# A change to a kernel

A Trainium2 kernel in raw Bass. Each change is traced through the code before it is run; then its result is given, and at the end why.

## The inputs

From the reference program:

~~~python
kernel_name = 'mk_xattn_ffn_d1_seqx_r4_cf50e4'
~~~

The reference program's inputs, by name, type and shape:

~~~text
x: float32 [2, 1024, 256]
ctx_1024: float32 [2, 77, 256]
mask_1xSxS2_ff0: float32 [1, 1024, 77]
L0_xattn_kernel_q: float32 [256, 256]
L0_xattn_bias_q: float32 [256]
L0_xattn_kernel_k: float32 [256, 256]
L0_xattn_bias_k: float32 [256]
L0_xattn_kernel_v: float32 [256, 256]
L0_xattn_bias_v: float32 [256]
L0_ffn_gate_w: float32 [256, 32]
L0_ffn_shared_gate_w: float32 [256, 512]
L0_ffn_shared_up_w: float32 [256, 512]
L0_ffn_shared_down_w: float32 [512, 256]
L0_ffn_routed_gate_w: float32 [32, 256, 512]
L0_ffn_routed_up_w: float32 [32, 256, 512]
L0_ffn_routed_down_w: float32 [32, 512, 256]
~~~

## The kernel

This version passes the check below.

~~~python
from contextlib import ExitStack
import concourse.bass as bass
from concourse import mybir
ALU = mybir.AluOpType
ACT = mybir.ActivationFunctionType
AX = mybir.AxisListType
F32 = mybir.dt.float32
BF16 = mybir.dt.bfloat16
I32 = mybir.dt.int32
U32 = mybir.dt.uint32
P = 128
def build_cross_attention_moe(nc, x, ctx_in, mask, wq, bq, wk, bk, wv, bv, gate_w,
                              sh_gate_w, sh_up_w, sh_down_w, ex_gate_w, ex_up_w, ex_down_w, out):
    B, S, D = x.shape
    KV = ctx_in.shape[1]
    NE = gate_w.shape[1]
    FF = sh_gate_w.shape[1]
    T = B * S
    NT = T // P
    NTB = S // P
    NU = NT // 2
    KD = D // P
    KF = FF // P
    GT = 512
    QUADS = 4
    LW = P // QUADS
    MAX_CHUNKS = NE + (T - NE) // LW
    STORE = 16
    SLOTS = (MAX_CHUNKS + STORE - 1) // STORE * STORE
    HALVES = 2
    DH = D // HALVES
    HR = P // HALVES
    RING = 6
    ROUNDS = NE // RING
    REST = NE % RING
    SORTED_RING = 4
    EPS = 1e-5
    SCALE = float(D) ** -0.5
    LOG_LW = LW.bit_length() - 1
    assert D == 256 and KD == 2 and GT == 4 * P and REST > 0 and FF == 512
    assert SLOTS < P
    x_t = x.rearrange("b s d -> (b s) d").rearrange("(i p) d -> p i d", p=P)
    out_t = out.rearrange("b s d -> (b s) d").rearrange("(i p) d -> p i d", p=P)
    sorted_rows = nc.dram_tensor("sorted_rows", [T, D], F32, kind="Internal").ap()
    sorted_t = sorted_rows.rearrange("(i p) d -> p i d", p=P)
    slot_rows = nc.dram_tensor("slot_rows", [SLOTS * LW, D], F32, kind="Internal").ap()
    slot_c = slot_rows.rearrange("(c t) (a d) -> c a t d", t=LW, a=HALVES)
    with ExitStack() as st:
        def sb(name, shape, dt=F32):
            return st.enter_context(nc.sbuf_tensor(name, shape, dt))
        def sem(name):
            return st.enter_context(nc.semaphore(name))
        bank = [st.enter_context(nc.psum_tensor(f"bank{i}", [P, 512], F32)) for i in range(8)]
        ident = sb("ident", [P, P])
        before = sb("before", [P, P], BF16)
        ones_bf = sb("ones_bf", [P, P], BF16)
        ones_row = sb("ones_row", [1, 2 * P])
        ones_scan = sb("ones_scan", [P, NE * NT])
        iota_row = sb("iota_row", [P, P])
        iota_p = sb("iota_p", [P, 1])
        power = sb("power", [P, NT])
        zeros = sb("zeros", [P, 1, D])
        h_place = sb("h_place", [P, 2 * KF * GT])
        taken = [0]
        def carve(parts, *shape):
            n = 1
            for s_ in shape:
                n *= s_
            a = taken[0]
            taken[0] += n
            assert taken[0] <= 2 * KF * GT
            view = h_place[0:parts, a:a + n]
            if len(shape) == 2:
                view = view.rearrange("p (a b) -> p a b", a=shape[0])
            return view
        h_s = h_place[:].rearrange("p (g m t) -> p g m t", g=2, m=KF)
        wq_sb = carve(P, KD, D)
        wk_sb = carve(P, KD, D)
        wv_sb = carve(P, KD, D)
        ctx_sb = carve(KV, B, D)
        ctxT = carve(P, KD, B * KV)
        wqT = carve(P, KD, D)
        kT = carve(P, KD, B * KV)
        bq_wide = carve(P, KD, P)
        mask_sb = carve(P, NTB, KV)
        bq_row = sb("bq_row", [1, D])
        bk_row = sb("bk_row", [1, D])
        bv_row = sb("bv_row", [1, D])
        v_sb = sb("v_sb", [KV, B, D])
        qk = sb("qk", [P, KD, B * KV])
        bias_k = sb("bias_k", [P, B * KV])
        LATE_WORDS = SLOTS * DH
        late = sb("late", [P, LATE_WORDS])
        late_taken = [0]
        def until_routed(parts, *shape):
            n = 1
            for s_ in shape:
                n *= s_
            a = late_taken[0]
            late_taken[0] += n
            assert late_taken[0] <= LATE_WORDS
            return late[0:parts, a:a + n]
        y_halves = late[:, 0:SLOTS * DH].rearrange("p (c d) -> p c d", c=SLOTS)
        y_all = y_halves[0:HR]
        xnT_first = until_routed(P, 3, KD, GT).rearrange("p (g k t) -> p g k t", g=3, k=KD)
        pair_flat = until_routed(P, 2, 2, KD, P)
        pairT = pair_flat.rearrange("p (a b c d) -> p a b c d", a=2, b=2, c=KD)
        sorted_own = until_routed(P, 4, D).rearrange("p (a d) -> p a d", a=4)
        mask_flat = until_routed(P, B, NTB, KV)
        mask_b = mask_flat.rearrange("p (b i k) -> p b i k", b=B, i=NTB)
        never_early = late[0:HR, late_taken[0]:]
        x1 = sb("x1", [P, NT, D])
        xs_flat = sb("xs_flat", [P, KD * (T + LW)])
        xn = xs_flat[:, 0:NT * D].rearrange("p (i d) -> p i d", i=NT)
        xsT = xs_flat[:].rearrange("p (k t) -> p k t", k=KD)
        tot_first = pair_flat.rearrange("p (w e i) -> p w e i", w=2, e=NE)
        tot, first = tot_first[:, 0], tot_first[:, 1]
        probs = sb("probs", [P, 6, KV])
        pT = sb("pT", [KV, 2, 2, P])
        stats1 = sb("stats1", [P, NT, 6])
        stats2 = sb("stats2", [P, NT, 6])
        mv1 = sb("mv1", [P, NT, 2])
        mv2 = sb("mv2", [P, NT, 2])
        var1 = sb("var1", [P, NT])
        var2 = sb("var2", [P, NT])
        rstd1 = sb("rstd1", [P, NT])
        shift1 = sb("shift1", [P, NT])
        rstd2 = sb("rstd2", [P, NT])
        nmax = sb("nmax", [P, NT])
        psum_p = sb("psum_p", [P, NT])
        rsum = sb("rsum", [P, NT])
        xnT_last = sb("xnT_last", [P, KD, GT])
        def xnT_of(g):
            return xnT_last if g == 3 else xnT_first[:, g]
        gate_sb = sb("gate_sb", [P, KD, NE])
        top8 = sb("top8", [P, NT, 8])
        idx8 = sb("idx8", [P, NT, 8], U32)
        half_tanh = sb("half_tanh", [P, NT])
        score = sb("score", [P, NT])
        expert_f = sb("expert_f", [P, NT])
        onehot = sb("onehot", [P, NT, NE], BF16)
        place = mask_flat[:, 0:NT * NE].rearrange("p (i e) -> p i e", i=NT)
        pos_f = sb("pos_f", [P, NT])
        pos = sb("pos", [P, NT], I32)
        count_f = sb("count_f", [P, NE])
        chunk_i = sb("chunk_i", [P, NE], I32)
        chunk_f = sb("chunk_f", [P, NE])
        chunk_cum = sb("chunk_cum", [P, NE])
        adjust = sb("adjust", [P, NE])
        padding = sb("padding", [P, NE])
        slot_f = sb("slot_f", [P, NT])
        slot_i = sb("slot_i", [P, NT], I32)
        done_before = sb("done_before", [P, NE])
        begin_f = sb("begin_f", [P, 1])
        begin = sb("begin", [1, P], I32)
        turn_first = sb("turn_first", [1, NE], I32)
        turn_end = sb("turn_end", [1, NE], I32)
        block_n = sb("block_n", [1, 1], I32)
        chunk_end = sb("chunk_end", [1, NE], I32)
        shg = sb("shg", [P, KD, FF])
        shu = sb("shu", [P, KD, FF])
        shd = sb("shd", [P, KF, D])
        ring_gu = sb("ring_gu", [P, RING, 2, KD, FF])
        ring_d = sb("ring_d", [P, RING, KF, D])
        taken[0] = 0
        g_silu = carve(P, P)
        h_r = carve(P, P)
        hT = carve(P, P)
        x_c = sb("x_c", [P, KD, LW])
        y_t = xn
        sorted_pair = [sorted_own[:, 0:2], sorted_own[:, 2:4]] + [
            pair_flat[:, 2 * D * b:2 * D * (b + 1)].rearrange("p (t d) -> p t d", t=2) for b in (0, 1)]
        x_in = [sem(f"x_in{g}") for g in range(4)]
        ctx_q_in = sem("ctx_q_in")
        k_bias_in = sem("k_bias_in")
        v_in = sem("v_in")
        mask_in = sem("mask_in")
        gate_in = sem("gate_in")
        shared_in = sem("shared_in")
        gu_in = [sem(f"gu_in{s}") for s in range(RING)]
        d_in = [sem(f"d_in{s}") for s in range(RING)]
        zeros_out = sem("zeros_out")
        scattered = sem("scattered")
        sorted_in = [sem(f"sorted_in{g}") for g in range(SORTED_RING)]
        y_stored = sem("y_stored")
        y_in = [sem(f"y_in{u}") for u in range(NU)]
        out_done = sem("out_done")
        pool_step = sem("pool_step")
        dve_step = sem("dve_step")
        consts = sem("consts")
        prep_pe = sem("prep_pe")
        prep_act = sem("prep_act")
        prep_dve = sem("prep_dve")
        ln1_stats = sem("ln1_stats")
        rstd1_ready = sem("rstd1_ready")
        xn_ready = sem("xn_ready")
        normT_done = sem("normT_done")
        pairT_ready = sem("pairT_ready")
        logits_ready = sem("logits_ready")
        scores_ready = sem("scores_ready")
        probs_ready = sem("probs_ready")
        probsT_done = sem("probsT_done")
        pT_ready = sem("pT_ready")
        av_ready = sem("av_ready")
        x1_ready = sem("x1_ready")
        ln2_stats = sem("ln2_stats")
        rstd2_ready = sem("rstd2_ready")
        xn2_ready = sem("xn2_ready")
        norm2T_done = sem("norm2T_done")
        xnT_ready = sem("xnT_ready")
        gate_ready = sem("gate_ready")
        top_ready = sem("top_ready")
        tanh_ready = sem("tanh_ready")
        score_ready = sem("score_ready")
        xs_ready = sem("xs_ready")
        onehot_ready = sem("onehot_ready")
        ranks_ready = sem("ranks_ready")
        pos_ready = sem("pos_ready")
        slot_ready = sem("slot_ready")
        begin_done = sem("begin_done")
        sortedT_done = sem("sortedT_done")
        xsT_ready = sem("xsT_ready")
        table_ready = sem("table_ready")
        sh_gu = sem("sh_gu")
        sh_tanh = sem("sh_tanh")
        sh_h = sem("sh_h")
        sh_down = sem("sh_down")
        residual_ready = sem("residual_ready")
        x1_part = sem("x1_part")
        x0_part = sem("x0_part")
        x0_used = sem("x0_used")
        begin_ready = sem("begin_ready")
        y_taken = sem("y_taken")
        g_done = sem("g_done")
        u_done = sem("u_done")
        silu_done = sem("silu_done")
        h_ready = sem("h_ready")
        hT_ready = sem("hT_ready")
        down_done = sem("down_done")
        y_ready = sem("y_ready")
        sum_ready = sem("sum_ready")
        pool_waited = sem("pool_waited")
        PARTS = "p (t n) -> p t n"
        FLAT = "p a b -> p (a b)"
        FREE1 = 1
        FREE2 = 2
        EARLY_PARTS = {t: t - 7 for t in range(7, NU + 6)}
        LATE = len(EARLY_PARTS)
        def shared_banks(n):
            if n == 3 * KF:
                return bank[4], bank[5]
            return (bank[6], bank[7]) if n < 2 * KF or n % 2 else (bank[2], bank[3])
        def chunk_count(eng):
            return eng.value_load(chunk_end[0:1, NE - 1:NE], min_val=NE, max_val=MAX_CHUNKS)
        def block_count(eng):
            return eng.value_load(block_n[0:1, 0:1], min_val=(NE - 1) // STORE, max_val=(MAX_CHUNKS - 1) // STORE)
        block = st.enter_context(nc.Block())
        @block.sync
        def _(sp):
            def load_gate_up(e, s):
                sp.dma_start(ring_gu[:, s, 0], ex_gate_w[bass.ds(e, 1)].rearrange("a (k p) f -> p (a k) f", p=P)).then_inc(gu_in[s], 16)
                sp.dma_start(ring_gu[:, s, 1], ex_up_w[bass.ds(e, 1)].rearrange("a (k p) f -> p (a k) f", p=P)).then_inc(gu_in[s], 16)
            def load_down(e, s):
                sp.dma_start(ring_d[:, s], ex_down_w[bass.ds(e, 1)].rearrange("a (m p) d -> p (a m) d", p=P)).then_inc(d_in[s], 16)
            def load_rows(dst, src, done):
                sp.dma_start(dst, src.rearrange("(k p) d -> p k d", p=P)).then_inc(done, 16)
            def load_bias(dst, src, done):
                sp.dma_start(dst[:], src.rearrange("(a d) -> a d", a=1)).then_inc(done, 16)
            sp.dma_start(ctx_sb, ctx_in.rearrange("b k d -> k b d")).then_inc(ctx_q_in, 16)
            load_rows(wq_sb, wq, ctx_q_in)
            load_rows(wk_sb, wk, k_bias_in)
            load_bias(bk_row, bk, k_bias_in)
            load_bias(bq_row, bq, k_bias_in)
            sp.dma_start(x1[:, 0:4], x_t[:, 0:4]).then_inc(x_in[0], 16)
            load_rows(wv_sb, wv, v_in)
            load_bias(bv_row, bv, v_in)
            sp.dma_start(mask_sb, mask[0].rearrange("(i p) k -> p i k", p=P)).then_inc(mask_in, 16)
            for g in range(1, 4):
                sp.dma_start(x1[:, 4 * g:4 * g + 4], x_t[:, 4 * g:4 * g + 4]).then_inc(x_in[g], 16)
            sp.dma_start(gate_sb[:], gate_w.rearrange("(k p) e -> p k e", p=P)).then_inc(gate_in, 16)
            sp.dma_start(shg[:], sh_gate_w.rearrange("(k p) f -> p k f", p=P)).then_inc(shared_in, 16)
            sp.dma_start(shu[:], sh_up_w.rearrange("(k p) f -> p k f", p=P)).then_inc(shared_in, 16)
            sp.dma_start(shd[:], sh_down_w.rearrange("(m p) d -> p m d", p=P)).then_inc(shared_in, 16)
            for s in range(RING):
                load_gate_up(s, s)
                load_down(s, s)
            sp.wait_ge(consts, 9)
            sp.dma_start(slot_rows[NE * LW:].rearrange("(p r) d -> p r d", p=P),
                         zeros[:].to_broadcast([P, (SLOTS - NE) * LW // P, D])).then_inc(zeros_out, 16)
            sp.wait_ge(scattered, 16 * NT)
            sp.wait_ge(slot_ready, 2)
            for u in range(NU):
                b = u % SORTED_RING
                if u >= SORTED_RING:
                    sp.wait_ge(sortedT_done, u - SORTED_RING + 1)
                sp.dma_start(sorted_pair[b], sorted_t[:, 2 * u:2 * u + 2]).then_inc(sorted_in[b], 16)
            sp.wait_ge(table_ready, 3)
            def refill(e, s):
                end = sp.value_load(chunk_end[0:1, bass.ds(e, 1)], min_val=1, max_val=MAX_CHUNKS)
                sp.wait_ge(u_done, end + FREE1)
                load_gate_up(e + RING, s)
                sp.wait_ge(down_done, end)
                load_down(e + RING, s)
            with sp.Fori(0, ROUNDS - 1) as it:
                for s in range(RING):
                    refill(RING * it + s, s)
            for s in range(REST):
                refill(RING * (ROUNDS - 1) + s, s)
            for u in range(NU):
                sp.wait_ge(sum_ready, u + 1)
                sp.dma_start(out_t[:, 2 * u:2 * u + 2], x1[:, 2 * u:2 * u + 2]).then_inc(out_done, 16)
            sp.wait_ge(out_done, 16 * NU)
        @block.gpsimd
        def _(pool):
            steps = [0]
            def step(ins):
                steps[0] += 1
                ins.then_inc(pool_step, 1)
                pool.wait_ge(pool_step, steps[0])
            g_ = nc.gpsimd
            step(g_.memset(ident[:], 0.0))
            g_.affine_select(out=ident[:], in_=ident[:], compare_op=ALU.not_equal, fill=1.0, base=0,
                             pattern=[[-1, P]], channel_multiplier=1).then_inc(consts, 1)
            g_.memset(ones_row[:], 1.0).then_inc(consts, 1)
            g_.memset(power[:], -0.5).then_inc(consts, 1)
            g_.memset(zeros[:], 0.0).then_inc(consts, 1)
            pool.wait_ge(consts, 4)
            def rstd_1(g):
                a = 4 * g
                pool.wait_ge(ln1_stats, 4 * g + 4)
                step(g_.tensor_scalar(var1[:, a:a + 4], mv1[:, a:a + 4, 1], EPS, None, ALU.add))
                step(g_.tensor_tensor(rstd1[:, a:a + 4], var1[:, a:a + 4], power[:, 0:4], ALU.pow))
                step(g_.tensor_tensor(shift1[:, a:a + 4], mv1[:, a:a + 4, 0], rstd1[:, a:a + 4], ALU.mult))
                g_.tensor_scalar(shift1[:, a:a + 4], shift1[:, a:a + 4], -1.0, None, ALU.mult).then_inc(rstd1_ready, 1)
            rstd_1(0)
            rstd_1(1)
            g_.memset(ones_bf[:], 1.0).then_inc(consts, 1)
            step(g_.memset(before[:], 0.0))
            g_.affine_select(out=before[:], in_=before[:], compare_op=ALU.is_ge, fill=1.0, base=0,
                             pattern=[[-1, P]], channel_multiplier=1).then_inc(consts, 1)
            g_.iota(iota_row[:], pattern=[[1, P]], base=0, channel_multiplier=0,
                    allow_small_or_imprecise_dtypes=True).then_inc(consts, 1)
            g_.iota(iota_p[:], pattern=[[0, 1]], base=0, channel_multiplier=1,
                    allow_small_or_imprecise_dtypes=True).then_inc(consts, 1)
            g_.memset(ones_scan[:], 1.0).then_inc(consts, 1)
            rstd_1(2)
            rstd_1(3)
            def rstd_2(u):
                a = 2 * u
                pool.wait_ge(ln2_stats, 2 * u + 2)
                step(g_.tensor_scalar(var2[:, a:a + 2], mv2[:, a:a + 2, 1], EPS, None, ALU.add))
                g_.tensor_tensor(rstd2[:, a:a + 2], var2[:, a:a + 2], power[:, 0:2], ALU.pow).then_inc(rstd2_ready, 1)
            def scores(u):
                a = 2 * u
                pool.wait_ge(tanh_ready, u + 1)
                g_.tensor_scalar(score[:, a:a + 2], half_tanh[:, a:a + 2], 0.5, 0.5, ALU.mult, ALU.add).then_inc(score_ready, 1)
            for t in range(4, NU + 7):
                if 0 <= t - 4 < NU:
                    rstd_2(t - 4)
                if 0 <= t - 7 < NU:
                    scores(t - 7)
            pool.wait_ge(xs_ready, NT)
            pool.wait_ge(pos_ready, 1)
            for i in range(NT):
                g_.indirect_dma_start(
                    out=sorted_rows, out_offset=bass.IndirectOffsetOnAxis(ap=pos[:, i:i + 1], axis=0),
                    in_=xn[:, i, :], in_offset=None).then_inc(scattered, 16)
            pool.wait_ge(scattered, 16 * NT)
            g_.memset(xsT[:, :, T:T + LW], 0.0).then_inc(xsT_ready, 1)
            pool.wait_ge(table_ready, 3)
            g_.memset(never_early, 0.0)
            pool.wait_ge(begin_ready, 1)
            pool.wait_ge(xsT_ready, NU + 1)
            n_chunks = chunk_count(pool)
            blocks = block_count(pool)
            with pool.Fori(0, n_chunks) as c:
                col = pool.value_load(begin[0:1, bass.ds(c, 1)], min_val=0, max_val=T)
                pool.wait_ge(x0_used, c + FREE1)
                g_.tensor_copy(x_c[:, 0], xsT[:, 0, bass.ds(col, LW)]).then_inc(x0_part, 1)
                pool.wait_ge(u_done, c + FREE1)
                g_.tensor_copy(x_c[:, 1], xsT[:, 1, bass.ds(col, LW)]).then_inc(x1_part, 1)
            pool.wait_ge(y_stored, HALVES * 16 * (blocks + 1))
            pool.sem_inc(pool_waited, 1)
            for i in range(NT):
                g_.indirect_dma_start(
                    out=y_t[:, i, :], out_offset=None, in_=slot_rows,
                    in_offset=bass.IndirectOffsetOnAxis(ap=slot_i[:, i:i + 1], axis=0)).then_inc(y_in[i // 2], 16)
        @block.vector
        def _(dve):
            v = nc.vector
            steps = [0]
            def step(ins):
                steps[0] += 1
                ins.then_inc(dve_step, 1)
                dve.wait_ge(dve_step, steps[0])
            def layer_stats(u, stats, mv, done):
                a = 2 * u
                steps[0] += 1
                v.bn_stats(stats[:, a], x1[:, a]).then_inc(dve_step, 1)
                step(v.bn_stats(stats[:, a + 1], x1[:, a + 1]))
                for i in (a, a + 1):
                    v.bn_aggr(mv[:, i], stats[:, i]).then_inc(done, 1)
            def stage_mask(u):
                a = 2 * u
                dve.wait_ge(logits_ready, u + 1)
                c = 2 * (u % 3)
                if u >= 3:
                    dve.wait_ge(probsT_done, u - 2)
                step(v.tensor_tensor(probs[:, c:c + 2], bank[1][:, 0:2 * KV].rearrange(PARTS, t=2),
                                     mask_b[:, a // NTB, a % NTB:a % NTB + 2], ALU.add))
                v.tensor_reduce(nmax[:, a:a + 2], probs[:, c:c + 2], AX.X, ALU.max, negate=True).then_inc(scores_ready, 1)
            def stage_x1(u):
                a = 2 * u
                dve.wait_ge(probs_ready, 2 * u + 2)
                step(v.reciprocal(rsum[:, a:a + 2], psum_p[:, a:a + 2]))
                dve.wait_ge(av_ready, u + 1)
                dve.wait_ge(xn_ready, 2 * u + 2)
                for j in (0, 1):
                    v.scalar_tensor_tensor(out=x1[:, a + j], in0=bank[3][:, j * D:(j + 1) * D],
                                           scalar=rsum[:, a + j:a + j + 1], in1=x1[:, a + j],
                                           op0=ALU.mult, op1=ALU.add).then_inc(x1_ready, 1)
                dve.wait_ge(x1_ready, 2 * u + 2)
                layer_stats(u, stats2, mv2, ln2_stats)
            def stage_xn2(u):
                a = 2 * u
                dve.wait_ge(rstd2_ready, u + 1)
                dve.wait_ge(normT_done, u + 1)
                for i in (a, a + 1):
                    v.tensor_scalar(xn[:, i], x1[:, i], mv2[:, i, 0:1], rstd2[:, i:i + 1],
                                    ALU.subtract, ALU.mult).then_inc(xn2_ready, 1)
            def stage_top(u):
                a = 2 * u
                dve.wait_ge(gate_ready, u + 1)
                for j in (0, 1):
                    g = bank[5][:, j * NE:(j + 1) * NE]
                    step(v.max(top8[:, a + j], g))
                    v.max_index(idx8[:, a + j], top8[:, a + j], g).then_inc(top_ready, 1)
            def shared_h(n):
                h = h_s[:, n // KF % 2, n % KF]
                g, u = shared_banks(n)
                dve.wait_ge(sh_tanh, n + 1)
                step(v.scalar_tensor_tensor(out=h, in0=h, scalar=1.0, in1=g[:], op0=ALU.add, op1=ALU.mult))
                v.scalar_tensor_tensor(out=h, in0=h, scalar=0.5, in1=u[:], op0=ALU.mult, op1=ALU.mult).then_inc(sh_h, 1)
            def shared_residual(w):
                dve.wait_ge(sh_down, w + 1)
                rows = x1[:, 2 * w:2 * w + 2]
                v.tensor_tensor(rows, bank[4 + w % 2][:].rearrange(PARTS, t=2), rows, ALU.add).then_inc(residual_ready, 1)
            dve.wait_ge(prep_pe, 1)
            v.tensor_copy(ctxT.rearrange("p k n -> p (k n)"), bank[6][:, 0:KD * B * KV]).then_inc(prep_dve, 1)
            for u in (0, 1):
                dve.wait_ge(x_in[0], 16)
                layer_stats(u, stats1, mv1, ln1_stats)
            dve.wait_ge(prep_pe, 4)
            v.tensor_copy(kT.rearrange("p k n -> p (k n)"), bank[5][:, 0:KD * B * KV]).then_inc(prep_dve, 1)
            dve.wait_ge(prep_pe, 5)
            step(v.tensor_scalar(bias_k[:], bank[1][:, 0:B * KV], SCALE, None, ALU.mult))
            dve.wait_ge(mask_in, 16)
            for b in range(B):
                v.tensor_tensor(mask_b[:, b], mask_sb,
                                bias_k[:, b * KV:(b + 1) * KV].rearrange("p (a k) -> p a k", a=1).to_broadcast([P, NTB, KV]),
                                ALU.add).then_inc(prep_dve, 1)
            for u in range(2, 4):
                dve.wait_ge(x_in[u // 2], 16)
                layer_stats(u, stats1, mv1, ln1_stats)
            dve.wait_ge(prep_dve, 4)
            for t in range(2, NU + 7):
                if 0 <= t - 4 < NU:
                    stage_x1(t - 4)
                if 0 <= t - 6 < NU:
                    stage_top(t - 6)
                if 0 <= t - 2 < NU:
                    stage_mask(t - 2)
                if t in (2, 3):
                    for u in (2 * t, 2 * t + 1):
                        dve.wait_ge(x_in[u // 2], 16)
                        layer_stats(u, stats1, mv1, ln1_stats)
                if 0 <= t - 4 < NU:
                    stage_xn2(t - 4)
                if t in EARLY_PARTS and EARLY_PARTS[t] < LATE - 1:
                    shared_h(EARLY_PARTS[t])
            dve.wait_ge(top_ready, NT)
            dve.wait_ge(consts, 9)
            step(v.tensor_copy(expert_f[:], idx8[:, :, 0]))
            v.tensor_tensor(onehot[:], iota_row[:, 0:NE].rearrange("p (a e) -> p a e", a=1).to_broadcast([P, NT, NE]),
                            expert_f[:].rearrange("p (i a) -> p i a", a=1).to_broadcast([P, NT, NE]),
                            ALU.is_equal).then_inc(onehot_ready, 1)
            shared_h(LATE - 1)
            dve.wait_ge(onehot_ready, 1)
            dve.wait_ge(ranks_ready, 1)
            step(v.tensor_copy(tot, bank[1][:].rearrange("p (i e) -> p e i", e=NE)))
            step(v.tensor_tensor_scan(first.rearrange(FLAT), ones_scan[:], tot.rearrange(FLAT), 0.0,
                                      ALU.mult, ALU.add))
            step(v.tensor_tensor(first, first, tot, ALU.subtract))
            step(v.tensor_tensor(place, bank[0][:].rearrange("p (i e) -> p i e", e=NE),
                                 first.rearrange("p e i -> p i e"), ALU.add))
            step(v.tensor_tensor(place, place, onehot[:], ALU.mult))
            step(v.tensor_reduce(pos_f[:], place, AX.X, ALU.add))
            v.tensor_copy(pos[:], pos_f[:]).then_inc(pos_ready, 1)
            step(v.tensor_reduce(count_f[:], tot, AX.X, ALU.add))
            step(v.tensor_scalar(chunk_f[:], count_f[:], 1.0, LW - 1.0, ALU.max, ALU.add))
            step(v.tensor_copy(chunk_i[:], chunk_f[:]))
            step(v.tensor_scalar(chunk_i[:], chunk_i[:], LOG_LW, None, ALU.arith_shift_right))
            step(v.tensor_copy(chunk_f[:], chunk_i[:]))
            steps[0] += 1
            v.tensor_tensor_scan(chunk_cum[:], ones_scan[:, 0:NE], chunk_f[:], 0.0, ALU.mult, ALU.add).then_inc(dve_step, 1)
            step(v.scalar_tensor_tensor(out=padding[:], in0=chunk_f[:], scalar=float(LW), in1=count_f[:],
                                        op0=ALU.mult, op1=ALU.subtract))
            step(v.tensor_tensor_scan(adjust[:], ones_scan[:, 0:NE], padding[:], 0.0, ALU.mult, ALU.add))
            step(v.tensor_tensor(adjust[:], adjust[:], padding[:], ALU.subtract))
            step(v.tensor_tensor(place, onehot[:],
                                 adjust[:].rearrange("p (a e) -> p a e", a=1).to_broadcast([P, NT, NE]), ALU.mult))
            step(v.tensor_reduce(slot_f[:], place, AX.X, ALU.add))
            step(v.tensor_tensor(slot_f[:], slot_f[:], pos_f[:], ALU.add))
            v.tensor_copy(slot_i[:], slot_f[:]).then_inc(slot_ready, 1)
            step(v.tensor_scalar(done_before[:], chunk_cum[:], iota_p[:], None, ALU.is_le))
            step(v.tensor_tensor(done_before[:], done_before[:], padding[:], ALU.mult))
            step(v.tensor_reduce(begin_f[:], done_before[:], AX.X, ALU.add))
            v.scalar_tensor_tensor(out=begin_f[:], in0=iota_p[:], scalar=float(LW), in1=begin_f[:],
                                   op0=ALU.mult, op1=ALU.subtract).then_inc(slot_ready, 1)
            step(v.tensor_scalar(block_n[:], chunk_cum[0:1, NE - 1:NE], -1.0, None, ALU.add))
            step(v.tensor_scalar(block_n[:], block_n[:], STORE.bit_length() - 1, None, ALU.arith_shift_right))
            v.tensor_copy(chunk_end[:], chunk_cum[0:1]).then_inc(table_ready, 1)
            v.tensor_scalar(turn_end[:], chunk_cum[0:1], 1.0, None, ALU.add).then_inc(table_ready, 1)
            v.scalar_tensor_tensor(out=turn_first[:], in0=chunk_cum[0:1], scalar=1.0, in1=chunk_f[0:1],
                                   op0=ALU.add, op1=ALU.subtract).then_inc(table_ready, 1)
            shared_residual(0)
            shared_residual(1)
            for n in range(LATE, 3 * KF):
                shared_h(n)
            for w in range(2, NU - 2):
                shared_residual(w)
            dve.wait_ge(begin_done, 1)
            v.tensor_scalar(begin[:], bank[1][0:1, 0:P], float(T), None, ALU.min).then_inc(begin_ready, 1)
            def gated(c):
                dve.wait_ge(silu_done, c + 1 + FREE1)
                dve.wait_ge(u_done, c + 1 + FREE1)
                dve.wait_ge(hT_ready, c + FREE1)
                v.tensor_tensor(h_r, g_silu, bank[1][:, 0:P], ALU.mult).then_inc(h_ready, 1)
            def turn_h(c):
                dve.wait_ge(h_ready, c + 1 + FREE1)
                v.transpose(hT, h_r).then_inc(hT_ready, 1)
            def sum_y(c):
                dve.wait_ge(y_taken, c + 1 + FREE2)
                sums = y_all[:, bass.ds(c, 1)].rearrange("p c d -> p (c d)")
                other = y_halves[HR:P, bass.ds(c, 1)].rearrange("p c d -> p (c d)")
                v.tensor_tensor(sums, other, sums, ALU.add).then_inc(y_ready, 1)
            n_chunks = chunk_count(dve)
            shared_h(3 * KF)
            gated(0)
            turn_h(0)
            gated(1)
            dve.wait_ge(down_done, 1)
            turn_h(1)
            with dve.Fori(2, n_chunks) as c:
                gated(c)
                dve.wait_ge(down_done, c)
                turn_h(c)
                sum_y(c - 2)
            sum_y(n_chunks - 2)
            sum_y(n_chunks - 1)
            for n in range(3 * KF + 1, 4 * KF):
                shared_h(n)
            for u in range(NU):
                if u >= NU - 2:
                    shared_residual(u)
                    dve.wait_ge(residual_ready, u + 1)
                dve.wait_ge(y_in[u], 32)
                v.tensor_tensor(x1[:, 2 * u:2 * u + 2], x1[:, 2 * u:2 * u + 2], y_t[:, 2 * u:2 * u + 2], ALU.add).then_inc(sum_ready, 1)
        @block.scalar
        def _(act):
            a_ = nc.scalar
            act.wait_ge(prep_pe, 2)
            a_.copy(wqT.rearrange("p k n -> p (k n)"), bank[7][:]).then_inc(prep_act, 1)
            act.wait_ge(prep_pe, 3)
            a_.copy(bq_wide.rearrange("p k n -> p (k n)"), bank[4][:, 0:KD * P]).then_inc(prep_act, 1)
            def normalise(u):
                act.wait_ge(rstd1_ready, u // 2 + 1)
                for i in (0, 1):
                    n = 2 * u + i
                    a_.activation(xn[:, n], x1[:, n], ACT.Identity, bias=shift1[:, n:n + 1],
                                  scale=rstd1[:, n:n + 1]).then_inc(xn_ready, 1)
            def keep_normT(u):
                act.wait_ge(normT_done, u + 1)
                if u >= 2:
                    act.wait_ge(logits_ready, u - 1)
                a_.copy(pairT[:, u % 2].rearrange("p j k c -> p (j k c)"), bank[0][:]).then_inc(pairT_ready, 1)
            def exponentials(u):
                act.wait_ge(scores_ready, u + 1)
                for i in (2 * u, 2 * u + 1):
                    p_i = probs[:, 2 * (u % 3) + i % 2]
                    a_.activation(p_i, p_i, ACT.Exp, bias=nmax[:, i:i + 1],
                                  accum_out=psum_p[:, i:i + 1]).then_inc(probs_ready, 1)
            def keep_probsT(u):
                act.wait_ge(probsT_done, u + 1)
                if u >= 2:
                    act.wait_ge(av_ready, u - 1)
                a_.copy(pT[:, u % 2].rearrange("p j c -> p (j c)"), bank[2][0:KV, 0:2 * P]).then_inc(pT_ready, 1)
            def keep_norm2T(u):
                act.wait_ge(norm2T_done, u + 1)
                a_.copy(xnT_of(u // 2)[:, :, 2 * P * (u % 2):2 * P * (u % 2 + 1)].rearrange("p k (j c) -> p j k c", j=2),
                        bank[4][:].rearrange("p (j k c) -> p j k c", j=2, k=KD)).then_inc(xnT_ready, 1)
            def top_tanh(u):
                act.wait_ge(top_ready, 2 * u + 2)
                a_.activation(half_tanh[:, 2 * u:2 * u + 2], top8[:, 2 * u:2 * u + 2, 0], ACT.Tanh,
                              scale=0.5).then_inc(tanh_ready, 1)
            act.wait_ge(prep_pe, 6)
            a_.mul(qk[:].rearrange("p k n -> p (k n)"), bank[2][:, 0:KD * B * KV], SCALE).then_inc(prep_act, 1)
            normalise(0)
            act.wait_ge(prep_pe, 7)
            a_.copy(v_sb[:].rearrange("p k n -> p (k n)"), bank[3][0:KV, 0:B * D]).then_inc(prep_act, 1)
            def scaled(u):
                act.wait_ge(score_ready, u + 1)
                act.wait_ge(norm2T_done, u + 1)
                for n in (2 * u, 2 * u + 1):
                    a_.activation(xn[:, n], xn[:, n], ACT.Copy, scale=score[:, n:n + 1]).then_inc(xs_ready, 1)
            def shared_tanh(n):
                act.wait_ge(sh_gu, n + 1)
                if n % KF == 0 and n >= 2 * KF:
                    act.wait_ge(sh_down, 2 * (n // KF - 2) + 2)
                a_.activation(h_s[:, n // KF % 2, n % KF], shared_banks(n)[0][:], ACT.Tanh, scale=0.5).then_inc(sh_tanh, 1)
            for t in range(1, NU + 8):
                if 0 <= t - 3 < NU:
                    exponentials(t - 3)
                if 0 <= t - 5 < NU:
                    keep_norm2T(t - 5)
                if 0 <= t - 3 < NU:
                    keep_probsT(t - 3)
                if 0 <= t - 1 < NU:
                    keep_normT(t - 1)
                if t < NU:
                    normalise(t)
                if 0 <= t - 8 < NU:
                    scaled(t - 8)
                if 0 <= t - 7 < NU:
                    top_tanh(t - 7)
                if t in EARLY_PARTS:
                    shared_tanh(EARLY_PARTS[t])
            for n in range(LATE, 3 * KF):
                shared_tanh(n)
            act.wait_ge(xsT_ready, 1)
            for u in range(NU):
                act.wait_ge(sortedT_done, u + 1)
                a_.copy(xsT[:, :, 2 * P * u:2 * P * (u + 1)].rearrange("p k (j c) -> p j k c", j=2),
                        bank[6 + u % 2][:].rearrange("p (j k c) -> p j k c", j=2, k=KD)).then_inc(xsT_ready, 1)
            def silu(c):
                act.wait_ge(g_done, c + 1)
                act.wait_ge(h_ready, c + FREE1)
                a_.activation(g_silu, bank[0][:, 0:P], ACT.Silu).then_inc(silu_done, 1)
            def take_y(c):
                act.wait_ge(down_done, c + 1)
                a_.copy(y_halves[:, bass.ds(c, 1)].rearrange("p c d -> p (c d)"), bank[2][:, 0:DH]).then_inc(y_taken, 1)
            def store_y(b, a):
                act.dma_start(slot_c[bass.ds(STORE * b, STORE), a].rearrange("c t d -> t c d"),
                              y_all[a * LW:(a + 1) * LW, bass.ds(STORE * b, STORE)]).then_inc(y_stored, 16)
            act.wait_ge(table_ready, 3)
            n_chunks = chunk_count(act)
            blocks = block_count(act)
            shared_tanh(3 * KF)
            act.wait_ge(zeros_out, 16)
            for j in range(STORE):
                silu(j)
                if j:
                    take_y(j - 1)
            with act.Fori(1, blocks) as b:
                for j in range(STORE):
                    silu(STORE * b + j)
                    take_y(STORE * b + j - 1)
                    if j == 3:
                        act.wait_ge(y_ready, STORE * b)
                    if j in (3, 8):
                        store_y(b - 1, j // 8)
            with act.Fori(STORE * blocks, n_chunks) as c:
                silu(c)
                take_y(c - 1)
            take_y(n_chunks - 1)
            act.wait_ge(y_ready, STORE * blocks)
            for a in range(HALVES):
                store_y(blocks - 1, a)
            act.wait_ge(y_ready, n_chunks)
            for a in range(HALVES):
                store_y(blocks, a)
            for n in range(3 * KF + 1, 4 * KF):
                shared_tanh(n)
        @block.tensor
        def _(pe):
            te = nc.tensor
            for credit in (y_taken, y_taken, silu_done, h_ready, hT_ready, x0_used, u_done):
                pe.sem_inc(credit, FREE1)
            pe.wait_ge(consts, 3)
            pe.wait_ge(ctx_q_in, 16 * 2)
            for k in range(KD):
                for b in range(B):
                    c = (k * B + b) * KV
                    ins = te.transpose(bank[6][:, c:c + KV], ctx_sb[:, b, k * P:(k + 1) * P], ident[0:KV, 0:KV])
            ins.then_inc(prep_pe, 1)
            for dk in range(KD):
                for ik in range(KD):
                    ins = te.transpose(bank[7][:, dk * D + ik * P:dk * D + (ik + 1) * P],
                                       wq_sb[:, ik, dk * P:(dk + 1) * P], ident[:])
            ins.then_inc(prep_pe, 1)
            pe.wait_ge(k_bias_in, 16 * 3)
            for dk in range(KD):
                ins = te.matmul(bank[4][:, dk * P:(dk + 1) * P], bq_row[:, dk * P:(dk + 1) * P],
                                ones_row[:, 0:P], start=True, stop=True)
            ins.then_inc(prep_pe, 1)
            pe.wait_ge(prep_dve, 1)
            for dk in range(KD):
                o = bank[5][:, dk * B * KV:(dk + 1) * B * KV]
                for ik in range(KD):
                    te.matmul(o, wk_sb[:, ik, dk * P:(dk + 1) * P], ctxT[:, ik], start=(ik == 0), stop=False)
                ins = te.matmul(o, bk_row[:, dk * P:(dk + 1) * P], ones_row[:, 0:B * KV], start=False, stop=True)
            ins.then_inc(prep_pe, 1)
            pe.wait_ge(prep_dve, 2)
            pe.wait_ge(prep_act, 2)
            for dk in range(KD):
                ins = te.matmul(bank[1][:, 0:B * KV], bq_wide[:, dk], kT[:, dk], start=(dk == 0), stop=(dk == KD - 1))
            ins.then_inc(prep_pe, 1)
            for ik in range(KD):
                for dk in range(KD):
                    ins = te.matmul(bank[2][:, ik * B * KV:(ik + 1) * B * KV], wqT[:, dk, ik * P:(ik + 1) * P],
                                    kT[:, dk], start=(dk == 0), stop=(dk == KD - 1))
            ins.then_inc(prep_pe, 1)
            pe.wait_ge(v_in, 16 * 2)
            for b in range(B):
                o = bank[3][0:KV, b * D:(b + 1) * D]
                for ik in range(KD):
                    te.matmul(o, ctxT[:, ik, b * KV:(b + 1) * KV], wv_sb[:, ik], start=(ik == 0), stop=False)
                ins = te.matmul(o, ones_row[:, 0:KV], bv_row[:], start=False, stop=True)
            ins.then_inc(prep_pe, 1)
            def transpose_pair(dst, src, a, done):
                for j in (0, 1):
                    for k in range(KD):
                        c = (j * KD + k) * P
                        ins = te.transpose(dst[:, c:c + P], src[:, a + j, k * P:(k + 1) * P], ident[:])
                ins.then_inc(done, 1)
            def norm_transposes(u):
                pe.wait_ge(xn_ready, 2 * u + 2)
                if u:
                    pe.wait_ge(pairT_ready, u)
                transpose_pair(bank[0], xn, 2 * u, normT_done)
            def logits(u):
                pe.wait_ge(pairT_ready, u + 1)
                if u:
                    pe.wait_ge(scores_ready, u)
                b = 2 * u // NTB
                for j in (0, 1):
                    for k in range(KD):
                        for h in (0, 1):
                            r = slice(h * 64, h * 64 + 64)
                            ins = te.matmul(bank[1][r, j * KV:(j + 1) * KV], pairT[:, u % 2, j, k, r],
                                            qk[:, k, b * KV:(b + 1) * KV], start=(k == 0), stop=(k == KD - 1))
                ins.then_inc(logits_ready, 1)
            def probs_transposes(u):
                pe.wait_ge(probs_ready, 2 * u + 2)
                if u:
                    pe.wait_ge(pT_ready, u)
                for j in (0, 1):
                    ins = te.transpose(bank[2][0:KV, j * P:(j + 1) * P], probs[:, 2 * (u % 3) + j], ident[:])
                ins.then_inc(probsT_done, 1)
            def attend(u):
                pe.wait_ge(pT_ready, u + 1)
                if u:
                    pe.wait_ge(x1_ready, 2 * u)
                for j in (0, 1):
                    ins = te.matmul(bank[3][:, j * D:(j + 1) * D], pT[:, u % 2, j], v_sb[:, 2 * u // NTB],
                                    start=True, stop=True)
                ins.then_inc(av_ready, 1)
            def norm2_transposes(u):
                pe.wait_ge(xn2_ready, 2 * u + 2)
                if u:
                    pe.wait_ge(xnT_ready, u)
                transpose_pair(bank[4], xn, 2 * u, norm2T_done)
            def gates(u):
                pe.wait_ge(xnT_ready, u + 1)
                if u:
                    pe.wait_ge(top_ready, 2 * u)
                for j in (0, 1):
                    for k in range(KD):
                        for h in range(4):
                            c = (2 * (u % 2) + j) * P + h * 32
                            ins = te.matmul(bank[5][h * 32:h * 32 + 32, j * NE:(j + 1) * NE], xnT_of(u // 2)[:, k, c:c + 32],
                                            gate_sb[:, k], start=(k == 0), stop=(k == KD - 1))
                ins.then_inc(gate_ready, 1)
            pe.wait_ge(prep_act, 4)
            pe.wait_ge(prep_dve, 4)
            def shared_up(n):
                g, m = n // KF, n % KF
                if 1 <= n < 2 * KF:
                    pe.wait_ge(sh_h, n)
                elif n > 2 * KF:
                    pe.wait_ge(sh_h, n - 1)
                pe.wait_ge(xnT_ready, 2 * g + 2)
                for w, dst in zip((shg, shu), shared_banks(n)):
                    for k in range(KD):
                        ins = te.matmul(dst[:], w[:, k, m * P:(m + 1) * P], xnT_of(g)[:, k],
                                        start=(k == 0), stop=(k == KD - 1))
                ins.then_inc(sh_gu, 1)
            def shared_down(w):
                pe.wait_ge(sh_h, KF * (w // 2 + 1))
                if w >= 2:
                    pe.wait_ge(residual_ready, w - 1)
                for j in (0, 1):
                    c = (2 * (w % 2) + j) * P
                    for m in range(KF):
                        ins = te.matmul(bank[4 + w % 2][:, j * D:(j + 1) * D], h_s[:, w // 2 % 2, m, c:c + P],
                                        shd[:, m], start=(m == 0), stop=(m == KF - 1))
                ins.then_inc(sh_down, 1)
            for t in range(1, NU + 7):
                if 0 <= t - 4 < NU:
                    attend(t - 4)
                if t == min(EARLY_PARTS):
                    pe.wait_ge(shared_in, 48)
                if 0 <= t - 5 < NU:
                    norm2_transposes(t - 5)
                if 0 <= t - 2 < NU:
                    logits(t - 2)
                if t == 6:
                    pe.wait_ge(gate_in, 16)
                if 0 <= t - 6 < NU:
                    gates(t - 6)
                if 0 <= t - 3 < NU:
                    probs_transposes(t - 3)
                if 0 <= t - 1 < NU:
                    norm_transposes(t - 1)
                if t in EARLY_PARTS:
                    shared_up(EARLY_PARTS[t])
            pe.wait_ge(onehot_ready, 1)
            pe.wait_ge(consts, 9)
            te.matmul(bank[0][:], before[:], onehot[:].rearrange("p i e -> p (i e)"), start=True, stop=True)
            te.matmul(bank[1][:], ones_bf[:], onehot[:].rearrange("p i e -> p (i e)"), start=True, stop=True).then_inc(ranks_ready, 1)
            shared_down(0)
            shared_down(1)
            for n in range(LATE, 3 * KF):
                shared_up(n)
            shared_down(2)
            shared_down(3)
            shared_down(4)
            def sorted_transposes(u):
                b = u % SORTED_RING
                pe.wait_ge(sorted_in[b], 16 * (u // SORTED_RING + 1))
                if u >= 2:
                    pe.wait_ge(xsT_ready, u)
                transpose_pair(bank[6 + u % 2], sorted_pair[b], 0, sortedT_done)
            for u in range(SORTED_RING):
                sorted_transposes(u)
            shared_down(5)
            pe.wait_ge(slot_ready, 2)
            te.matmul(bank[1][0:1, 0:P], begin_f[:], ident[:], start=True, stop=True).then_inc(begin_done, 1)
            for u in range(SORTED_RING, NU):
                sorted_transposes(u)
            pe.wait_ge(residual_ready, NU - 2)
            shared_up(3 * KF)
            def gate_up(w, s):
                def part(g, k):
                    columns = ring_gu[:, s, g, k].rearrange("p (m q f) -> p q m f", q=QUADS, f=LW)
                    for q in range(QUADS):
                        ins = te.matmul(bank[g][q * LW:(q + 1) * LW, 0:P].rearrange("p (m f) -> p m f", f=LW),
                                        x_c[:, k], columns[:, q], start=(k == 0), stop=(k == KD - 1))
                    return ins
                pe.wait_ge(x0_part, w)
                pe.wait_ge(silu_done, w)
                part(0, 0)
                pe.wait_ge(h_ready, w)
                part(1, 0).then_inc(x0_used, 1)
                pe.wait_ge(x1_part, w)
                part(0, 1).then_inc(g_done, 1)
                part(1, 1).then_inc(u_done, 1)
            def down_of(w, s):
                pe.wait_ge(hT_ready, w)
                pe.wait_ge(y_taken, w)
                for m in range(HALVES):
                    for half in range(HALVES):
                        for a in range(HALVES):
                            r = half * HR + a * LW
                            f = HALVES * half + m
                            ins = te.matmul(bank[2][r:r + LW, 0:DH], hT[:, f * LW:(f + 1) * LW],
                                            ring_d[:, s, f, a * DH:(a + 1) * DH],
                                            start=(m == 0), stop=(m == HALVES - 1))
                ins.then_inc(down_done, 1)
            n_chunks = chunk_count(pe)
            def expert(w, e, s, before, landed):
                pe.wait_ge(gu_in[s], 2 * landed)
                gate_up(w, s)
                end = pe.value_load(turn_end[0:1, bass.ds(e, 1)], min_val=2, max_val=MAX_CHUNKS + 1)
                if before is None:
                    with pe.If(it > 0):
                        down_of(w, RING - 1)
                else:
                    down_of(w, before)
                pe.wait_ge(d_in[s], landed)
                with pe.If(w + 1 < end):
                    with pe.Fori(w + 1, end) as more:
                        gate_up(more, s)
                        down_of(more, s)
                    pe.nop()
                return end
            with pe.Fori(0, ROUNDS) as it:
                w = pe.value_load(turn_first[0:1, bass.ds(RING * it, 1)], min_val=1, max_val=MAX_CHUNKS)
                for s in range(RING):
                    w = expert(w, RING * it + s, s, s - 1 if s else None, 16 * it + 16)
            w = pe.value_load(turn_first[0:1, RING * ROUNDS:RING * ROUNDS + 1], min_val=1, max_val=MAX_CHUNKS)
            for s in range(REST):
                w = expert(w, RING * ROUNDS + s, s, s - 1 if s else RING - 1, 16 * ROUNDS + 16)
            down_of(n_chunks + 1, REST - 1)
            shared_up(3 * KF + 1)
            pe.wait_ge(y_taken, n_chunks + FREE2)
            shared_up(3 * KF + 2)
            shared_up(3 * KF + 3)
            shared_down(6)
            shared_down(7)
    return nc
_INS = ["x", "ctx_1024", "mask_1xSxS2_ff0", "L0_xattn_kernel_q", "L0_xattn_bias_q", "L0_xattn_kernel_k",
        "L0_xattn_bias_k", "L0_xattn_kernel_v", "L0_xattn_bias_v", "L0_ffn_gate_w",
        "L0_ffn_shared_gate_w", "L0_ffn_shared_up_w", "L0_ffn_shared_down_w",
        "L0_ffn_routed_gate_w", "L0_ffn_routed_up_w", "L0_ffn_routed_down_w"]
def kernel(**inputs):
    import numpy as _np
    import concourse.bacc as _bacc
    from concourse import mybir as _mybir
    from concourse.bass_utils import run_bass_kernel_spmd as _run
    nc = _bacc.Bacc("TRN2", target_bir_lowering=False, num_devices=1)
    arrays, args = {}, []
    for name in _INS:
        a = _np.ascontiguousarray(inputs[name])
        arrays[f"in_{name}_dram"] = a
        args.append(nc.dram_tensor(f"in_{name}_dram", a.shape, _mybir.dt.from_np(a.dtype), kind="ExternalInput").ap())
    shape = inputs["x"].shape
    args.append(nc.dram_tensor("out_0_dram", shape, _mybir.dt.float32, kind="ExternalOutput").ap())
    build_cross_attention_moe(nc, *args)
    r = _run(nc, [arrays], core_ids=[0])
    return r.results[0]["out_0_dram"]
~~~

## The check

Each version is built for the chip and then run in the instruction-level simulator with its race detector on. The run must end, and the outputs must be finite and agree with the reference within bounds. A version can fail by a data race, a semaphore race, a deadlock, NaN or inf, wrong values, a read of memory that it has not written, or a refusal by the build. The simulator fills memory that was never written with NaN and refuses most reads of bytes that still belong to an earlier tile.

## Change 1, to the kernel above

~~~diff
--- before.py
+++ after.py
@@ -8,6 +8,7 @@
 BF16 = mybir.dt.bfloat16
 I32 = mybir.dt.int32
 U32 = mybir.dt.uint32
+U16 = mybir.dt.uint16
 P = 128
 def build_cross_attention_moe(nc, x, ctx_in, mask, wq, bq, wk, bk, wv, bv, gate_w,
                               sh_gate_w, sh_up_w, sh_down_w, ex_gate_w, ex_up_w, ex_down_w, out):
@@ -152,7 +153,7 @@
         slot_i = sb("slot_i", [P, NT], I32)
         done_before = sb("done_before", [P, NE])
         begin_f = sb("begin_f", [P, 1])
-        begin = sb("begin", [1, P], I32)
+        begin = sb("begin", [1, P], U16)
         turn_first = sb("turn_first", [1, NE], I32)
         turn_end = sb("turn_end", [1, NE], I32)
         block_n = sb("block_n", [1, 1], I32)
@@ -368,17 +369,8 @@
             pool.wait_ge(scattered, 16 * NT)
             g_.memset(xsT[:, :, T:T + LW], 0.0).then_inc(xsT_ready, 1)
             pool.wait_ge(table_ready, 3)
-            g_.memset(never_early, 0.0)
-            pool.wait_ge(begin_ready, 1)
-            pool.wait_ge(xsT_ready, NU + 1)
-            n_chunks = chunk_count(pool)
+            g_.memset(never_early, 0.0).then_inc(xsT_ready, 1)
             blocks = block_count(pool)
-            with pool.Fori(0, n_chunks) as c:
-                col = pool.value_load(begin[0:1, bass.ds(c, 1)], min_val=0, max_val=T)
-                pool.wait_ge(x0_used, c + FREE1)
-                g_.tensor_copy(x_c[:, 0], xsT[:, 0, bass.ds(col, LW)]).then_inc(x0_part, 1)
-                pool.wait_ge(u_done, c + FREE1)
-                g_.tensor_copy(x_c[:, 1], xsT[:, 1, bass.ds(col, LW)]).then_inc(x1_part, 1)
             pool.wait_ge(y_stored, HALVES * 16 * (blocks + 1))
             pool.sem_inc(pool_waited, 1)
             for i in range(NT):
@@ -649,6 +641,19 @@
             def take_y(c):
                 act.wait_ge(down_done, c + 1)
                 a_.copy(y_halves[:, bass.ds(c, 1)].rearrange("p c d -> p (c d)"), bank[2][:, 0:DH]).then_inc(y_taken, 1)
+            def take_x(c, k):
+                act.wait_ge((x0_used, u_done)[k], c + FREE1)
+                tokens = xsT[:, k, bass.ds(col_of[0], LW)]
+                a_.copy(x_c[:, k], tokens).then_inc((x0_part, x1_part)[k], 1)
+            col_of = [None]
+            def chunk(c, first=False):
+                col_of[0] = nc.values_load(begin[0:1, bass.ds(c + 1, 1)], engines=(mybir.EngineType.Activation,), min_val=0, max_val=T,
+                                           skip_runtime_bounds_check_because="held to the number of tokens where it is written")
+                take_x(c + 1, 0)
+                silu(c)
+                take_x(c + 1, 1)
+                if not first:
+                    take_y(c - 1)
             def store_y(b, a):
                 act.dma_start(slot_c[bass.ds(STORE * b, STORE), a].rearrange("c t d -> t c d"),
                               y_all[a * LW:(a + 1) * LW, bass.ds(STORE * b, STORE)]).then_inc(y_stored, 16)
@@ -657,21 +662,22 @@
             blocks = block_count(act)
             shared_tanh(3 * KF)
             act.wait_ge(zeros_out, 16)
+            act.wait_ge(begin_ready, 1)
+            act.wait_ge(xsT_ready, NU + 2)
+            col_of[0] = 0
+            take_x(0, 0)
+            take_x(0, 1)
             for j in range(STORE):
-                silu(j)
-                if j:
-                    take_y(j - 1)
+                chunk(j, first=(j == 0))
             with act.Fori(1, blocks) as b:
                 for j in range(STORE):
-                    silu(STORE * b + j)
-                    take_y(STORE * b + j - 1)
+                    chunk(STORE * b + j)
                     if j == 3:
                         act.wait_ge(y_ready, STORE * b)
                     if j in (3, 8):
                         store_y(b - 1, j // 8)
             with act.Fori(STORE * blocks, n_chunks) as c:
-                silu(c)
-                take_y(c - 1)
+                chunk(c)
             take_y(n_chunks - 1)
             act.wait_ge(y_ready, STORE * blocks)
             for a in range(HALVES):
~~~

### Trace

1. The diff, hunk by hunk.
 - `U16` is a new dtype name.
 - `begin` becomes `[1, P]` in `U16`.
 - Pool: the waits on `begin_ready` and `xsT_ready >= NU + 1` go, as does `chunk_count(pool)` and the loop that copied `xsT` into `x_c`. `never_early`'s memset gains `.then_inc(xsT_ready, 1)`.
 - ACT helpers: `take_x` copies `xsT` to `x_c` and increments `x0_part`/`x1_part`. `chunk` loads `begin[c + 1]`, then does take_x, silu, take_x, take_y.
 - ACT main: waits on `begin_ready` and `xsT_ready >= NU + 2`, two take_x for chunk 0, then `chunk` in place of silu/take_y in all three loops.

2. Sizes. `bank[1][:]` of 512 columns viewed as `(i e)`, and `xnT_of` with g up to 3 at GT = 512, give NT = 16, T = 2048, NU = 8, NE = 32. LW = 32, MAX_CHUNKS = 32 + 2016 // 32 = 95, SLOTS = 96, ROUNDS = 5, REST = 2.

3. Can U16 hold `begin`, and does the index stay inside? DVE writes `min(value, 2048)`, non-negative for every chunk. The largest index loaded is c + 1 = 95, below 128. At c + 1 = n_chunks all experts are done, so the value is 32·n_chunks minus all padding, which is 2048. The read `xsT[:, k, 2048:2080]` is the zeroed tail, inside T + LW columns. The write goes PSUM to SBUF on VectorE, and the 4-byte rule concerns writes into PSUM only. Whether the register load takes a 2-byte source is the builder's affair; the printed lines do not decide it.

4. Does the ACT order deadlock against PE? PE gives credits of 1 to `x0_used`, `u_done`, `silu_done`, `h_ready`, `hT_ready` and 2 to `y_taken`.
 - First trip: take_x(0, 0) and take_x(0, 1) wait for 1, met by credits. gate_up(1) then runs and brings `x0_used` to 2, which frees take_x(1, 0). `g_done` 1 frees silu(0); `u_done` 2 frees take_x(1, 1).
 - Middle, c = 20: take_x(21, 0) wants `x0_used` 22, from gate_up(21), which needs `x0_part` 21 (take_x(20, 0), already issued), `silu_done` 21 (silu(19)) and `h_ready` 21 (gated(19)). gated(19) needs silu(19), `u_done` 21 and turn_h(18). take_y(19) wants `down_done` 20, which down_of(21) gives with `y_taken` 21, that is take_y(18). All precede.
 - Last, c = n − 1: take_x(n, 0) wants `x0_used` n + 1, given by gate_up(n), the final one. It closes with a spare copy that nobody reads. take_y(n − 1) gets down_of(n + 1).
 No cycle.

5. Are `x_c` and the gathered rows still protected? `x_c[:, k]` is rewritten only after `x0_used` or `u_done` for the previous chunk. The later gather writes `y_t`, which aliases `xs_flat`. Pool waits for `y_stored`; the last stores are issued after `y_ready >= n_chunks`, which follows take_y(n − 1), behind the last take_x on ACT's strict FIFO queue. That closes through `y_stored`.

6. The removed Pool waits. `begin_ready` now guards ACT before its first `begin` load. `xsT_ready >= 9` becomes `>= 10` on ACT: one tail memset, eight transposed copies, one `never_early` memset. The total is exact, so the last wait is met only when all ten have happened.

7. Who else waits on `xsT_ready` at smaller values? Two places, neither altered:
 - ACT: `act.wait_ge(xsT_ready, 1)` before its copies.
 - PE: `if u >= 2: pe.wait_ge(xsT_ready, u)` in `sorted_transposes(u)`, before writing `bank[6 + u % 2]`.
 In the old code the tail memset made 1, and ACT's copy v, issued after seeing 1, made v + 2. So `xsT_ready >= u` meant copies 0 to u − 2 were done, and copy u − 2 is the reader of the bank that transpose u overwrites.

8. With the new increment, does `>= 2` still mean copy 0 is done? Pool's second increment needs only `table_ready` 3, which DVE raises right after the slot work and before `shared_residual(0)`. Nothing orders it with the ACT copies. Value 2 can be tail memset plus copy 0, or tail memset plus `never_early`. For u = 2 the second case lets PE write bank 6 while ACT copy 0 may still read it. For u = 3, value 3 may be both memsets plus copy 0, with copy 1 still reading bank 7. The off-by-one persists to u = 7.

9. Could another wait order PE behind the copy? `sorted_transposes(2)` waits on `sorted_in[2] >= 16`, a DMA SP issues after `scattered` and `slot_ready`, with no dependence on ACT's copies because `u < SORTED_RING`. For u ≥ 4 SP waits on `sortedT_done`, which is PE's own increment. `shared_down(5)`, between u = 3 and u = 4, waits on `sh_h` and `residual_ready`, neither of which is given by these copies. No line restores the order.

10. Could `never_early` always come after the small waits? Pool reaches it after the tail memset and `table_ready`. PE's waits come after `sorted_in`, which SP starts after the same `scattered` event and `slot_ready` 2. The memset covers several thousand words per partition, so its completion lands anywhere around the eight copies. No line delays it past the copies: ACT's wait on 10 holds ACT only after them. The increment from Pool and those from ACT on one semaphore are unordered, while PE waits at values in between.

11. Is the consequence also a bank conflict? The Trainium skill's PSUM page says a TensorE write and a ScalarE read in one bank and quadrant at once collide with no arbitration. So the same fault can surface as a data race on banks 6 and 7. The ambiguous wait, however, precedes the overwriting transpose in program order.

12. Weighing. The ring order, the begin range, the spare chunk and the aliasing of `y_t` all close. The U16 register load stays open but has no printed line against it. The extra `.then_inc(xsT_ready, 1)` is unordered on every schedule with ACT's copy increments, and PE's `pe.wait_ge(xsT_ready, u)` can be met by either set. The forecast is a semaphore race at `sorted_transposes`, with a data race on banks 6 and 7 as its consequence and the nearest alternative report.

Verdict before the run: it fails with a semaphore race (chance of passing: 7 in 100).

### Result

The version failed with a data race.

~~~text
PsumBankConflict: PSUM bank conflict (core 0): Activation READ(bank6) and the earlier PE WRITE(bank6) both use PSUM bank 6, partitions 0-31, and nothing orders them: the earlier instruction is PE instruction #418 and engine Activation is only synchronized with PE instructions through #410.
Prior Instruction I-2931 :  PE Matmult out=[dt.float32@bank6_set+384:[[512, 128], [1, 128]]] in=[dt.float32@ident_set:[[128, 128], [1, 128]], dt.float32@late_set+3456:[[12288, 128], [1, 128]]] start_tensor_calc=True stop_tensor_calc=True is_transpose=True tile_size=(128, 128) tile_position=(0, 0)  update:S[sortedT_done]++1
Current Instruction I-1277 : ACT TensorCopy wait:S[sortedT_done]>=1 out=[dt.float32@xs_flat_set:[[4160, 128], [128, 2], [2080, 2], [1, 128]]] in=[dt.float32@bank6_set:[[512, 128], [1, 512]]]  update:S[xsT_ready]++1
~~~

## Trying a fix

Step 8 found this: late_set+3456 is sorted_pair[2], so PE #418 ends sorted_transposes(2), and the ACT read into xs_flat_set from bank 6 is copy 0. The memset of never_early needs a count outside xsT_ready; begin_ready has only the same ACT waiter.

~~~diff
--- before.py
+++ after.py
@@ -370,5 +370,5 @@
             g_.memset(xsT[:, :, T:T + LW], 0.0).then_inc(xsT_ready, 1)
             pool.wait_ge(table_ready, 3)
-            g_.memset(never_early, 0.0).then_inc(xsT_ready, 1)
+            g_.memset(never_early, 0.0).then_inc(begin_ready, 1)
             blocks = block_count(pool)
             pool.wait_ge(y_stored, HALVES * 16 * (blocks + 1))
@@ -663,6 +663,6 @@
             shared_tanh(3 * KF)
             act.wait_ge(zeros_out, 16)
-            act.wait_ge(begin_ready, 1)
-            act.wait_ge(xsT_ready, NU + 2)
+            act.wait_ge(begin_ready, 2)
+            act.wait_ge(xsT_ready, NU + 1)
             col_of[0] = 0
             take_x(0, 0)
~~~

xsT_ready again holds only the tail memset and eight copies, nine in all, so PE's wait for u proves copy u - 2. begin_ready receives exactly two increments, one from DVE and one from Pool, and its sole wait counts both, so their order is immaterial. ACT still starts after never_early is written. The remaining risk is a fault hidden later, in the U16 register load or the new chunk order. Chance of passing: 88 in 100.

The patched version passed the check.

The pass confirms that moving the `never_early` count cures the race. It was not run on a chip. The two moved counts were tested together, not singly. ACT still waits for the same ten increments and the one from DVE, so the patch adds no order on ACT and gives up no part of the change. The pass also bears out the `U16` load and the new chunk order on the check's inputs.

## Why change 1 failed

The deciding rule comes from the code's own count: a wait for at least a value proves a given event only if no set of increments without that event can reach the value. Before the change every increment of `xsT_ready` after the tail memset was an ACT copy, made in queue order. The memset of `never_early` had no increment, which protected PE's waits.

The fault is real on hardware too: copy 0 can read group 2's rows in place of group 0's, or PE's write and ACT's read can collide, which the Trainium skill's PSUM page says can return wrong data.

The trace in hindsight. Steps 7 to 9 found the cause and the pair, and they hold: transpose group 2 into bank 6 against ACT copy 0. Step 12 went wrong only in ranking. It chose a semaphore race, and step 11 supported that with "precedes the overwriting transpose in program order".

That assumed, unchecked, that the ambiguous wait would be reported before the bank access. The printed code showed the memory conflict outright: ACT's copy waits only for `sortedT_done >= u + 1`, and step 9 had found no other wait that orders PE behind that copy. The check lists a data race as its own failure.

Step 6 treated the exact total of 10 as a sound closing for ACT. It is, but the partial values of the same semaphore were what mattered, as step 7 then noted. The patched version keeps the exact total for ACT over two semaphores and leaves the partial values to the copies.

To carry over. When a change adds an increment to a semaphore that any engine waits on at intermediate values, recount what each such value proves, and name the memory accesses left unordered, since the checker may report those rather than the wait.
